# Per-half completion semaphores for the expert-output scatter-add into `out`

A Trainium2 kernel in raw Bass, reviewed for correctness before it was run.

## The reference

~~~python
import numpy as np
import jax
import jax.numpy as jnp
def _softmax(x, axis=-1):
    return jax.nn.softmax(x, axis=axis)
def _gelu(x):
    return jax.nn.gelu(x, approximate=True)
def _silu(x):
    return jax.nn.silu(x)
def _sigmoid(x):
    return jax.nn.sigmoid(x)
def _layernorm(x, axis=-1, eps=1e-05):
    m = jnp.mean(x, axis=axis, keepdims=True)
    v = jnp.var(x, axis=axis, keepdims=True)
    return (x - m) / jnp.sqrt(v + eps)
def _scatter_add(tgt, idx, src, axis=0):
    return tgt.at[idx].add(src)
def _segment_sum(src, seg, n):
    return jax.ops.segment_sum(src, seg, n)
kernel_name = 'mk_gps_d1_gnn_r8_dbdb60'
def setup_inputs(seed: int=0):
    np.random.seed(seed)
    _w = jnp.asarray
    def _rec_inputs():
        import jax
        import jax.numpy as jnp
        _gk = jax.random.key(seed)
        x = -6.415e-05 + 1 * jax.random.normal(jax.random.fold_in(_gk, 1), (1250, 1024), jnp.float32)
        src = jax.random.randint(jax.random.fold_in(_gk, 2), (20000,), 0, 1250, jnp.int32)
        dst = jnp.minimum((1250 * jax.random.uniform(jax.random.fold_in(_gk, 3), (20000,)) ** 2.0).astype(jnp.int32), 9999)
        _o = jnp.argsort(dst, stable=True)
        src = src[_o]
        dst = dst[_o]
        return (x, src, dst)
    x, src, dst = _rec_inputs()
    def _L0_gnn_setup():
        import jax, jax.numpy as jnp
        import numpy as np
        NEG_SLOPE = 0.1
        EPS = 1e-05
        key = jax.random.key(seed)
        k1, k2, k3, k4, k5 = jax.random.split(key, 5)
        N, E, DIN, DOUT = (1250, 20000, 1024, 1024)
        x = jax.random.normal(k1, (N, DIN), dtype=jnp.float32)
        W = jax.random.normal(k2, (DIN, DOUT), dtype=jnp.float32) * 0.02
        a = jax.random.normal(k3, (1, 2 * DOUT), dtype=jnp.float32) * 0.02
        src = jax.random.randint(k4, (E,), 0, N, dtype=jnp.int64)
        dst = jax.random.randint(k5, (E,), 0, N, dtype=jnp.int64)
        return {'x': x, 'W': W, 'a': a, 'src': src, 'dst': dst}
    _L0_gnn_all = _L0_gnn_setup()
    _L0_gnn_in = {k: v for k, v in _L0_gnn_all.items() if k in ('W', 'a')}
    del _L0_gnn_all
    def _L0_mix_setup():
        import jax, jax.numpy as jnp
        import numpy as np
        B, N, D = (4, 512, 1024)
        key = jax.random.key(seed)
        kx, kql, kqr, kk, kv = jax.random.split(key, 5)
        std = 1.0 / D
        return {'x': jax.random.normal(kx, (B, N, D), dtype=jnp.float32), 'w_query_left': jax.random.normal(kql, (D, D), dtype=jnp.float32) * std, 'w_query_right': jax.random.normal(kqr, (D, D), dtype=jnp.float32) * std, 'w_key': jax.random.normal(kk, (D, D), dtype=jnp.float32) * std, 'w_value': jax.random.normal(kv, (D, D), dtype=jnp.float32) * std}
    _L0_mix_all = _L0_mix_setup()
    _L0_mix_in = {k: v for k, v in _L0_mix_all.items() if k in ('w_query_left', 'w_query_right', 'w_key', 'w_value')}
    del _L0_mix_all
    def _L0_ffn_setup():
        import jax, jax.numpy as jnp
        import numpy as np
        B, S, D, E, K = (4, 256, 1024, 8, 2)
        EPS, W_THRES, TEMP = (0.0001, 0.1, 1.0)
        key = jax.random.key(seed)
        k1, k2, k3, k4, k5 = jax.random.split(key, 5)
        x = jax.random.normal(k1, (B, S, D), dtype=jnp.float32)
        gate_W = jax.random.normal(k2, (D, E), dtype=jnp.float32) * 0.02
        gate_b = jnp.zeros((E,), dtype=jnp.float32)
        expert_W = jax.random.normal(k3, (E, D, D), dtype=jnp.float32) * 0.02
        expert_b = jnp.zeros((E, D), dtype=jnp.float32)
        return {'x': x, 'gate_W': gate_W, 'gate_b': gate_b, 'expert_W': expert_W, 'expert_b': expert_b}
    _L0_ffn_all = _L0_ffn_setup()
    _L0_ffn_in = {k: v for k, v in _L0_ffn_all.items() if k in ('gate_W', 'gate_b', 'expert_W', 'expert_b')}
    del _L0_ffn_all
    return {'x': x, 'src': src, 'dst': dst, 'L0_gnn_W': _L0_gnn_in['W'], 'L0_gnn_a': _L0_gnn_in['a'], 'L0_mix_w_query_left': _L0_mix_in['w_query_left'], 'L0_mix_w_query_right': _L0_mix_in['w_query_right'], 'L0_mix_w_key': _L0_mix_in['w_key'], 'L0_mix_w_value': _L0_mix_in['w_value'], 'L0_ffn_gate_W': _L0_ffn_in['gate_W'], 'L0_ffn_gate_b': _L0_ffn_in['gate_b'], 'L0_ffn_expert_W': _L0_ffn_in['expert_W'], 'L0_ffn_expert_b': _L0_ffn_in['expert_b']}
def reference(x, src, dst, L0_gnn_W, L0_gnn_a, L0_mix_w_query_left, L0_mix_w_query_right, L0_mix_w_key, L0_mix_w_value, L0_ffn_gate_W, L0_ffn_gate_b, L0_ffn_expert_W, L0_ffn_expert_b):
    import jax
    import jax.numpy as jnp
    def _L0_gnn_ref(x, W, a, src, dst):
        import jax, jax.numpy as jnp
        import numpy as np
        NEG_SLOPE = 0.1
        EPS = 1e-05
        N = x.shape[0]
        d = W.shape[1]
        h = x @ W
        a_l, a_r = (a[0, :d], a[0, d:])
        al = h @ a_l
        ar = h @ a_r
        e = jnp.exp(-jax.nn.leaky_relu(al[src] + ar[dst], negative_slope=NEG_SLOPE))
        rowsum = jax.ops.segment_sum(e, src, num_segments=N)
        h_prime = jax.ops.segment_sum(e[:, None] * h[dst], src, num_segments=N)
        h_prime = h_prime / (rowsum[:, None] + EPS)
        return jax.nn.elu(h_prime)
    def _L0_mix_ref(x, w_query_left, w_query_right, w_key, w_value):
        import jax, jax.numpy as jnp
        import numpy as np
        B, N, D = (4, 512, 1024)
        query_left = jnp.einsum('bnd,de->bne', x, w_query_left)
        query_right = jnp.einsum('bnd,de->bne', x, w_query_right)
        key = jnp.einsum('bnd,de->bne', x, w_key)
        value = jnp.einsum('bnd,de->bne', x, w_value)
        query = query_left * query_right
        kv_attn = jnp.einsum('bnd,bne->bde', key, value)
        linear_attn = jnp.einsum('bnd,bde->bne', query, kv_attn)
        return linear_attn
    def _L0_ffn_ref(x, gate_W, gate_b, expert_W, expert_b):
        import jax, jax.numpy as jnp
        import numpy as np
        B, S, D, E, K = (4, 256, 1024, 8, 2)
        EPS, W_THRES, TEMP = (0.0001, 0.1, 1.0)
        scores = jnp.maximum((x @ gate_W + gate_b) / TEMP, EPS)
        p = jax.nn.softmax(scores, axis=-1)
        _, topk_idx = jax.lax.top_k(p, K)
        topk_mask = jax.nn.one_hot(topk_idx, E, dtype=p.dtype).sum(-2) > 0
        w = jnp.maximum(p, W_THRES)
        w_gather = jnp.take_along_axis(w, topk_idx, axis=-1)
        total = jax.lax.stop_gradient(w_gather.sum(-1, keepdims=True))
        w = w / total
        comb = jnp.where(topk_mask, w, jnp.zeros_like(w))
        y = jnp.einsum('bsd,edf->bsef', x, expert_W) + expert_b
        out = jnp.einsum('bsef,bse->bsf', y, comb) / K
        return out
    xn = _layernorm(x, axis=-1)
    x = x + _L0_gnn_ref(xn, L0_gnn_W, L0_gnn_a, src, dst) + _L0_mix_ref(xn[None], L0_mix_w_query_left, L0_mix_w_query_right, L0_mix_w_key, L0_mix_w_value)[0]
    x = x + _L0_ffn_ref(_layernorm(x, axis=-1)[None], L0_ffn_gate_W, L0_ffn_gate_b, L0_ffn_expert_W, L0_ffn_expert_b)[0]
    return x
_drawn_inputs = setup_inputs
def setup_inputs(seed=0):
    import zlib
    import numpy as np
    out = dict(_drawn_inputs(seed))
    spreads = {'L0_ffn_gate_b': (0.0, 0.592), 'L0_ffn_expert_b': (0.0, 0.8)}
    factors = {'L0_mix_w_query_left': 8.0,
     'L0_mix_w_query_right': 8.0,
     'L0_mix_w_key': 8.0,
     'L0_mix_w_value': 8.0,
     'L0_gnn_a': 8.0}
    for name, (base, spread) in spreads.items():
        noise = np.random.default_rng([zlib.crc32(name.encode()), seed]).standard_normal(out[name].shape)
        drawn = base * np.exp(spread * noise) if base else spread * noise
        out[name] = jnp.asarray(drawn.astype(out[name].dtype))
    for name, factor in factors.items():
        out[name] = (out[name] * factor).astype(out[name].dtype)
    return out
~~~

## The kernel before

This version passed the check below.

Parts that the change does not touch are left out, as marked.

~~~python
from contextlib import ExitStack
import concourse.bass as bass
from concourse import mybir
def gps_layer(nc, x, src, dst, gnn_W, gnn_a, w_ql, w_qr, w_key, w_value, gate_W, gate_b, expert_W, expert_b, out):
    f32, f32r = mybir.dt.float32, mybir.dt.float32r
    f16, bf16 = mybir.dt.float16, mybir.dt.bfloat16
    i32, i16, u8 = mybir.dt.int32, mybir.dt.int16, mybir.dt.uint8
    ALU, ACT, AX = mybir.AluOpType, mybir.ActivationFunctionType, mybir.AxisListType
    P = 128
    N, D = x.shape
    E = src.shape[0]
    NE = expert_b.shape[0]
    NT = (N + P - 1) // P
    KB = D // P
    HALF = 512
    NH = D // HALF
    MB = HALF // P
    ROWS = [min(P, N - t * P) for t in range(NT)]
    EP = 125
    EC = E // EP
    assert EP * EC == E
    NB = 7
    GSH = 8
    GS = 1 << GSH
    NGR = (N + GS - 1) // GS
    NBK = NGR * NT
    NC = (E + NBK * (P - 1)) // P
    NC = (NC + 15) // 16 * 16
    TB = 2
    NTK = NC // TB
    NEG_SLOPE, GNN_EPS, LN_EPS, GATE_EPS, W_THRES, TOPK = 0.1, 1e-5, 1e-5, 1e-4, 0.1, 2
    NBLK = (TOPK * N + NE * P) // P
    NSLOT = NBLK + 2
    AT_ONCE = 3
    F32_MAX = 3.4028234e38
    QC = []
# ... lines 37 to 39 left out
    QW = max(w for _, w in QC)
    assert sum(w for _, w in QC) == N and N % 2 == 0
    base = (nc.sbuf_base + 31) // 32 * 32
    RING, BIG, ACC, RAW, QT, SMALL = 0, 16384, 36864, 47104, 49152, 52224
    ctx = ExitStack()
    with ctx:
# ... lines 46 to 58 left out
        def sem(name):
            return ctx.enter_context(nc.semaphore(name))
# ... lines 61 to 67 left out
        UPPER = [sum(KB - i for i in range(m)) * P for m in range(KB)]
        NUP = UPPER[-1] + P
        LOWER = {}
# ... lines 71 to 73 left out
        NLOW = len(LOWER) * P
# ... lines 75 to 84 left out
        A = ACC
# ... lines 86 to 88 left out
        X = A + 6144
        qs = at("qs", X, [P, 3, QW])
        HR = 6
        HOT = X + 1664
# ... lines 93 to 95 left out
        CNT = A + 8960
# ... lines 97 to 106 left out
        TAIL = BIG + 2 * KB * N
# ... lines 108 to 118 left out
        HB = NT // 2
# ... lines 120 to 124 left out
        BS = 64
# ... lines 126 to 136 left out
        ATT_N = NT * P
# ... lines 138 to 157 left out
        EX = BIG + 3 * KB * D
# ... lines 159 to 167 left out
        G = RAW
# ... lines 169 to 206 left out
        YB = G
# ... lines 208 to 215 left out
        slot_e = gate("slot_e", [P, NSLOT])
        row_of = at("row_of", RAW + 2 * NT * NE, [P, NH, NSLOT], i32)
        assert NH * NSLOT <= NT * NE
        ident = small("ident", [P, P])
# ... lines 220 to 231 left out
        SH = small_at[0]
# ... lines 233 to 246 left out
        pad_t = at("pad_t", SH + 88, [P, 2, NE])
        out_seen = at("out_seen", SH + 104, [P, NE])
        al2 = small("al2", [P, NH, NT])
        ar2 = small("ar2", [P, NH, NT])
# ... lines 251 to 256 left out
        tok_now = small("tok_now", [P, 1], i32)
        row_put = small("row_put", [P, NH], i32)
        hexp = small("hexp", [P, 1])
        rank = small("rank", [P, NE])
        ps = ctx.enter_context(nc.psum_tensor("ps", [P, 8, HALF], f32))
        kv_d = nc.dram_tensor("kv_d", (D, D), f32).ap()
        mix_d = nc.dram_tensor("mix_d", (N, D), f32).ap()
        xn2_d = nc.dram_tensor("xn2_d", (N, D), f32).ap()
        h_d = nc.dram_tensor("h_d", (N, D), f32).ap()
        q_d = nc.dram_tensor("q_d", (D, N), f32).ap()
        al_d = nc.dram_tensor("al_d", (NT * P, 1), f32).ap()
        tab_d = nc.dram_tensor("tab_d", (P * NC, 1), i32).ap()
        def half(w, h):
            return w.rearrange("(k p) n -> p k n", p=P)[:, :, h * HALF:(h + 1) * HALF]
        CH = [half(w_value, 0), half(w_key, 0), half(w_key, 1), half(w_value, 1), half(w_key, 0), half(w_key, 1),
              half(gnn_W, 0), half(gnn_W, 1)]
        C_W, C_END = 6, 8
        NQ = 2 * KB
        def q_unit(i):
            return (w_ql, w_qr)[i % 2].rearrange("(k p) n -> p k n", p=P)[:, :, i // 2 * P:(i // 2 + 1) * P]
        UNITS = 4
# ... lines 278 to 281 left out
        G_PIECES = []
# ... lines 283 to 289 left out
        LOW_KEYS = list(LOWER)
        LOW_BANKS = [LOW_KEYS[i:i + 4] for i in range(0, len(LOW_KEYS), 4)]
# ... lines 292 to 315 left out
            return first["MIX"] + NH * t + h
        s_x = [sem(f"s_xt{t}") for t in range(NT)]
        s_raw = [sem(f"s_raw{i}") for i in range(2)]
        s_const, s_edges, s_a, s_gw = (sem(n) for n in ("s_const", "s_edges", "s_a", "s_gw"))
        s_xn, s_xhi, s_xlo = sem("s_xn"), sem("s_xhi"), sem("s_xlo")
        s_whi, s_wlo = sem("s_whi"), sem("s_wlo")
        s_full, s_free_act, s_free_dve = sem("s_full"), sem("s_free_act"), sem("s_free_dve")
        s_hi = sem("s_hi")
        s_kvs = [sem(f"s_kvs{i}") for i in range(4)]
        s_xn2 = sem("s_xn2")
        s_ms = [sem(f"s_ms{i}") for i in range(2)]
        s_hst = [sem(f"s_hst{i}") for i in range(4)]
        s_qs = [sem(f"s_qs{c}") for c in range(3)]
        s_q = [sem(f"s_q{i}") for i in range(3)]
        s_qhi, s_qlo = sem("s_qhi"), sem("s_qlo")
        s_kvu = [sem(f"s_kvu{i}") for i in range(2 * UNITS)]
        s_kvhi, s_kvlo = sem("s_kvhi"), sem("s_kvlo")
        s_al, s_alsum, s_ald = sem("s_al"), sem("s_alsum"), sem("s_ald")
        s_alb = [sem(f"s_alb{i}") for i in range(2)]
        s_hhi, s_hlo = sem("s_hhi"), sem("s_hlo")
        s_hot, s_counted, s_cadd, s_cz = sem("s_hot"), sem("s_counted"), sem("s_cadd"), sem("s_cz")
        s_tz0, s_tz, s_scat, s_tabr = sem("s_tz0"), sem("s_tz"), sem("s_scat"), sem("s_tabr")
        s_edge, s_in = sem("s_edge"), sem("s_in")
        s_off, s_offp, s_offi = sem("s_off"), sem("s_offp"), sem("s_offi")
        s_tri, s_tot, s_totp, s_pos = sem("s_tri"), sem("s_tot"), sem("s_totp"), sem("s_pos")
        s_z, s_e, s_att, s_atthi, s_attlo = sem("s_z"), sem("s_e"), sem("s_att"), sem("s_atthi"), sem("s_attlo")
        s_mx = [sem(f"s_mx{i}") for i in range(2)]
        s_part, s_sum = sem("s_part"), sem("s_sum")
        s_rsum, s_x2, s_xm = sem("s_rsum"), sem("s_x2"), sem("s_xm")
        s_x2s = [sem(f"s_x2s{i}") for i in range(2)]
        s_var, s_sd = sem("s_var"), sem("s_sd")
        s_xn2d = [sem(f"s_xn2d{i}") for i in range(2)]
        s_gate_used, s_gate, s_gexp = sem("s_gate_used"), sem("s_gate"), sem("s_gexp")
        s_tri2, s_gtot, s_gtotp, s_toks, s_tokp, s_route = (sem(n) for n in (
            "s_tri2", "s_gtot", "s_gtotp", "s_toks", "s_tokp", "s_route"))
        s_er = [sem(f"s_er{k}") for k in range(KB)]
        s_wtab, s_wsum, s_wslot = sem("s_wtab"), sem("s_wsum"), sem("s_wslot")
        s_bias = [sem(f"s_bias{i}") for i in range(2)]
        s_ehi, s_elo = sem("s_ehi"), sem("s_elo")
        s_gx, s_tok, s_tr, s_lhi, s_llo, s_mm, s_ye = (sem(n) for n in (
            "s_gx", "s_tok", "s_tr", "s_lhi", "s_llo", "s_mm", "s_ye"))
        s_passed = sem("s_passed")
        s_put, s_sum2, s_sc = sem("s_put"), sem("s_sum2"), sem("s_sc")
        s_gpos, s_non, s_nonp, s_pre, s_padt, s_pad, s_padp, s_rows, s_step = (sem(n) for n in (
            "s_gpos", "s_non", "s_nonp", "s_pre", "s_padt", "s_pad", "s_padp", "s_rows", "s_step"))
        s_chain = sem("s_chain")
        s_pool = sem("s_pool")
        block = ctx.enter_context(nc.Block())
        ring_free = {2: first["T0"] + KB, 3: first["KV0"] + 4, 4: first["KV0"] + KB, 5: first["T1"] + KB,
                     6: first["KV1"] + 4, 7: first["KV1"] + KB}
        GNN_END = gnn_job[NT - 1] + 3
        def tick_slots(j):
            per_job = 2
            return range(min(NTK, per_job * max(0, j - 2)), min(NTK, per_job * max(0, j - 1)))
        SPLITS = {("T", 0): {2: 1, 4: 1, 5: 1, 6: 1}, ("KV", 0): {0: 2, 1: 1, 2: 1, 4: 2, 5: 1, 6: 1},
                  ("T", 1): {1: 1, 2: 1, 3: 1, 4: 1}, ("KV", 1): {0: 2, 1: 1, 2: 1, 4: 2, 5: 1, 6: 1}}
        LOADS = [2, 0, 1, 1, 2, 0, 1, 1]
        def splits(stage, h, m):
            return SPLITS[stage, h].get(m, 0)
        TICK_JOBS = 2 + (NTK + 1) // 2
        assert TICK_JOBS <= 3 * NQ + 2 * NH * 2
        @block.sync
        def _(sp):
            def load_unit(u):
                c, r = divmod(u, UNITS)
                if u >= 2:
                    sp.wait_ge(s_wlo, u - 1)
                sp.dma_start(w_raw[:, u % 2], CH[c][:, 2 * r:2 * r + 2, :]).then_inc(s_raw[u % 2], 16)
            for t in range(NT):
                sp.dma_start(acc[0:ROWS[t], t, :], x[t * P:t * P + ROWS[t], :]).then_inc(s_x[t], 16)
                if t == 0:
                    sp.dma_start(src_i[0:EP, :], src.rearrange("(p c) -> p c", c=EC)).then_inc(s_edges, 16)
                    sp.dma_start(dst_i[0:EP, :], dst.rearrange("(p c) -> p c", c=EC)).then_inc(s_edges, 16)
            sp.wait_ge(s_tz0, 1)
            sp.dma_start(tab_d.rearrange("(p c) o -> p (c o)", c=NC), tab_0[:, :]).then_inc(s_tz, 16)
            def load_x(tiles):
                for t in tiles:
                    sp.dma_start(acc[0:ROWS[t], t, :], x[t * P:t * P + ROWS[t], :]).then_inc(s_x[t], 16)
            u = 0
            while u < 2 * UNITS + 2:
                load_unit(u)
                u += 1
            for h in range(NH):
                for m in range(KB):
                    if h == 1 and m == 0:
# ... lines 401 to 474 left out
            for s in s_ms:
                sp.wait_ge(s, 16 * NT)
            for t in range(NT + 1):
                if t + 2 < NT:
                    sp.wait_ge(s_z, t + 1)
                    sp.dma_start(al_bc[:, t % 2, :], al_d[(t + 2) * P:(t + 3) * P, :].rearrange("p o -> o p").partition_broadcast(P)).then_inc(s_alb[t % 2], 16)
                if t < NT:
                    if t >= 2:
                        sp.wait_ge(s_x2s[t % 2], 16 * (t // 2))
                    sp.dma_start(mix_in[0:ROWS[t], t % 2, :], mix_d[t * P:t * P + ROWS[t], :]).then_inc(s_mx[t % 2], 16)
                    sp.dma_start(x_in[0:ROWS[t], t % 2, :], x[t * P:t * P + ROWS[t], :]).then_inc(s_mx[t % 2], 16)
                if t == 0:
                    sp.dma_start(gw[:, :, :], gate_W.rearrange("(k p) e -> p k e", p=P)).then_inc(s_gw, 16)
                    sp.dma_start(gb[:, :], gate_b.rearrange("(o e) -> o e", o=1).partition_broadcast(P)).then_inc(s_gw, 16)
                if t >= 1:
                    i = t - 1
                    sp.wait_ge(s_xn2, NT + i + 1)
                    sp.dma_start(xn2_d[i * P:i * P + ROWS[i], :], xn2[0:ROWS[i], i % 2, :]).then_inc(s_xn2d[i % 2], 16)
                    sp.dma_start(out[i * P:i * P + ROWS[i], :], x_in[0:ROWS[i], i % 2, :]).then_inc(s_x2s[i % 2], 16)
            def load_expert(e, running=None):
                for k in range(KB):
                    if running is not None and k == AT_ONCE:
                        sp.wait_ge(s_gx, first_block[running] * 16 + 32)
                    if e >= 1:
                        sp.wait_ge(s_elo, KB * (e - 1) + k + 1)
                    sp.dma_start(e_raw[k][:, :], expert_W[e, k * P:(k + 1) * P, :]).then_inc(s_er[k], 16)
            def load_bias(e):
                sp.dma_start(bias[:, e % 2, :], expert_b[e:e + 1, :].partition_broadcast(P)).then_inc(s_bias[e % 2], 16)
            sp.wait_ge(s_x2, NT)
            sp.wait_ge(s_full, GNN_END)
            load_expert(0)
            load_bias(0)
            load_bias(1)
            load_expert(1)
            sp.wait_ge(s_route, 1)
            first_block = [sp.value_load(bounds[0:1, e:e + 1], min_val=0, max_val=NBLK) for e in range(NE + 1)]
            for e in range(NE - 1):
                if e + 2 < NE:
                    load_expert(e + 2, running=e)
                if e >= 1:
                    sp.wait_ge(s_ye, first_block[e] * 2 + 2)
                    load_bias(e + 1)
            sp.wait_ge(s_sc, first_block[NE] * 32 + 16)
            sp.sem_inc(s_passed, 1)
            for i in range(2):
                sp.wait_ge(s_x2s[i], 16 * (NT // 2))
        @block.gpsimd
        def _(pool):
            nc.gpsimd.memset(ident[:, :], 0.0).then_inc(s_pool, 1)
            nc.gpsimd.memset(ones[:, :], 1.0).then_inc(s_const, 1)
            pool.wait_ge(s_pool, 1)
            nc.gpsimd.affine_select(out=ident[:, :], in_=ident[:, :], compare_op=ALU.not_equal, fill=1.0,
                                    base=0, pattern=[[-1, P]], channel_multiplier=1).then_inc(s_const, 1)
            nc.gpsimd.iota(rank[:, :], [[-1, NE]], base=NE, channel_multiplier=0,
                           allow_small_or_imprecise_dtypes=True).then_inc(s_const, 1)
            nc.gpsimd.memset(tab_0[:, :], 0).then_inc(s_tz0, 1)
            nc.gpsimd.memset(hexp[:, :], -0.5).then_inc(s_pool, 1)
            e_ = slice(0, EP)
            pool.wait_ge(s_edge, 1)
            for g in range(NGR):
                for b in range(g * NT, (g + 1) * NT):
                    last = nc.gpsimd.tensor_scalar(in8[e_, b, :], bk_f[e_, :], float(b), None, ALU.is_equal)
                last.then_inc(s_in, 1)
            pool.wait_ge(s_full, NB)
            nc.gpsimd.memset(tri[:, :], 0.0).then_inc(s_pool, 1)
            pool.wait_ge(s_pool, 3)
            nc.gpsimd.affine_select(out=tri[:, :], in_=tri[:, :], compare_op=ALU.is_ge, fill=1.0,
                                    base=0, pattern=[[-1, P]], channel_multiplier=1).then_inc(s_tri, 1)
            nc.gpsimd.iota(chunk_no[:, :], [[P, 2]], base=0, channel_multiplier=1,
                           allow_small_or_imprecise_dtypes=True).then_inc(s_tri, 1)
            pool.wait_ge(s_tz, 16)
            pool.wait_ge(s_pos, 1)
            for j in range(EC):
                nc.gpsimd.indirect_dma_start(out=tab_d, out_offset=bass.IndirectOffsetOnAxis(ap=addr_i[0:EP, j:j + 1], axis=0),
                                             in_=val_i[0:EP, j:j + 1], in_offset=None).then_inc(s_scat, 16)
            nc.gpsimd.iota(iota_g[:, :], [[1, GS]], base=1, channel_multiplier=0,
                           allow_small_or_imprecise_dtypes=True).then_inc(s_cz, 1)
            pool.wait_ge(s_wlo, UNITS * C_END)
            pool.wait_ge(s_alsum, 1)
            nc.gpsimd.memset(cnt[:, :, :, :].rearrange("p g t s -> p (g t s)").bitcast(f32), 0.0).then_inc(s_cz, 1)
            def sum_tiles(t):
                pool.wait_ge(s_att, t + 1)
                if t >= 2:
                    pool.wait_ge(s_full, gnn_job[t - 2] + 3)
                if t == 0:
# ... lines 560 to 562 left out
                z, o, half_t = att[t % 2], att_sum[:, t % 2, :], NT // 2
                nc.gpsimd.tensor_tensor(att_part[:, :, :], z[:, 0:half_t, :], z[:, half_t:NT, :], ALU.add).then_inc(s_part, 1)
                pool.wait_ge(s_part, 3 * t + 1)
                nc.gpsimd.tensor_tensor(att_part[:, 0:2, :], att_part[:, 0:2, :], att_part[:, 2:4, :], ALU.add).then_inc(s_part, 1)
                pool.wait_ge(s_part, 3 * t + 2)
                nc.gpsimd.tensor_tensor(att_part[:, 0, :], att_part[:, 0, :], att_part[:, 1, :], ALU.add).then_inc(s_part, 1)
                pool.wait_ge(s_part, 3 * t + 3)
                nc.gpsimd.tensor_tensor(o, att_part[:, 0, :], att_part[:, 4, :], ALU.add).then_inc(s_sum, 1)
            sum_tiles(0)
            for t in range(NT + 2):
                if t >= 2:
                    pool.wait_ge(s_var, NT + t - 1)
                    nc.gpsimd.tensor_tensor(nt2[:, :], mv[:, 1:2], hexp[:, :], ALU.pow).then_inc(s_sd, 1)
                if t + 1 < NT:
                    sum_tiles(t + 1)
                if 1 <= t <= NT:
                    i = t - 1
                    pool.wait_ge(s_mx[i % 2], 32 * (i // 2 + 1))
                    v = x_in[0:ROWS[i], i % 2, :]
                    nc.gpsimd.tensor_tensor(v, v, mix_in[0:ROWS[i], i % 2, :], ALU.add).then_inc(s_xm, 1)
            pool.wait_ge(s_att, NT)
            nc.gpsimd.memset(tri2[:, :], 0.0).then_inc(s_pool, 1)
            pool.wait_ge(s_pool, 4)
            nc.gpsimd.affine_select(out=tri2[:, :], in_=tri2[:, :], compare_op=ALU.is_ge, fill=1.0,
                                    base=0, pattern=[[-1, P]], channel_multiplier=1).then_inc(s_tri2, 1)
            nc.gpsimd.iota(tok[:, :], [[P, NT]], base=0, channel_multiplier=1,
                           allow_small_or_imprecise_dtypes=True).then_inc(s_tri2, 1)
            nc.gpsimd.iota(io16[:, :], [[1, P]], base=0, channel_multiplier=0,
                           allow_small_or_imprecise_dtypes=True).then_inc(s_tri2, 1)
            for i in range(2):
                pool.wait_ge(s_xn2d[i], 16 * (NT // 2))
                pool.wait_ge(s_x2s[i], 16 * (NT // 2))
            steps = [0]
            def step(i):
                steps[0] += 1
                i.then_inc(s_step, 1)
                pool.wait_ge(s_step, steps[0])
            def over_two(v):
                return v.unsqueeze(1).to_broadcast([P, 2, NE])
            G = nc.gpsimd
            pool.wait_ge(s_gpos, 1)
            step(G.tensor_scalar(last_p[:, :], g_cum[:, :], -1.0, float(P), ALU.add, ALU.mult))
            G.tensor_scalar(last_b[:, :], g_cum[:, :], -1.0, None, ALU.add)
            step(G.tensor_tensor(pad_in[:, :, :], g_pos[:, 0:2, :], over_two(last_p[:, :]), ALU.subtract))
            step(G.tensor_scalar(pad_in[:, :, :], pad_in[:, :, :], 0.0, -1.0, ALU.is_ge, ALU.mult))
            step(G.tensor_tensor(pad_in[:, :, :], pad_in[:, :, :], g_mask[:, 0:2, :], ALU.mult))
            step(G.tensor_scalar(pad_in[:, :, :], pad_in[:, :, :], 1.0, None, ALU.add))
            G.tensor_tensor(pad_n[:, :], pad_in[:, 0, :], pad_in[:, 1, :], ALU.add).then_inc(s_non, 1)
            pool.wait_ge(s_route, 1)
            def gather(i):
                nc.gpsimd.tensor_copy(tok_now[:, :], tok_of[:, bass.ds(i, 1)]).then_inc(s_tok, 1)
                pool.wait_ge(s_tok, i + 1)
                pool.sem_inc(s_passed, 1)
                nc.gpsimd.indirect_dma_start(out=gx[:, :], out_offset=None, in_=xn2_d,
                                             in_offset=bass.IndirectOffsetOnAxis(ap=tok_now[:, :], axis=0)).then_inc(s_gx, 16)
            gather(0)
            pool.wait_ge(s_pre, 1)
            step(G.tensor_tensor(pad_at[:, 0, :], pad_pre[:, :], pad_0[:, :], ALU.add))
            step(G.tensor_tensor(pad_at[:, 0, :], pad_at[:, 0, :], last_p[:, :], ALU.subtract))
            step(G.tensor_tensor(pad_at[:, 1, :], pad_at[:, 0, :], pad_in[:, 0, :], ALU.add))
            step(G.tensor_scalar(pad_ok[:, :, :], pad_at[:, :, :], float(P), None, ALU.is_lt))
            step(G.tensor_tensor(pad_ok[:, :, :], pad_ok[:, :, :], pad_in[:, :, :], ALU.mult))
            G.tensor_tensor(pad_t[:, :, :], pad_ok[:, :, :], tokv[:, 0:2].unsqueeze(2).to_broadcast([P, 2, NE]),
                            ALU.mult).then_inc(s_padt, 1)
            blocks = pool.value_load(bounds[0:1, NE:NE + 1], min_val=NE, max_val=NBLK)
            pool.wait_ge(s_tr, 2)
            gather(1)
            pool.wait_ge(s_rows, NH)
            pool.dma_start(out_seen[:, :], out[0:P, 0:NE]).then_inc(s_sc, 16)
            with pool.Fori(0, blocks) as i:
                pool.wait_ge(s_tr, i * 2 + 4)
                gather(i + 2)
                pool.wait_ge(s_sc, i * 32 + 16)
                pool.sem_inc(s_passed, 1)
                nc.gpsimd.tensor_copy(row_put[:, :].unsqueeze(2), row_of[:, :, bass.ds(i, 1)]).then_inc(s_put, 1)
                pool.wait_ge(s_put, i + 1)
                pool.sem_inc(s_passed, 1)
                for h in range(NH):
                    c = slice(h * HALF, (h + 1) * HALF)
                    pool.wait_ge(s_sum2, i * 2 + (2 + h))
                    pool.sem_inc(s_passed, 1)
                    nc.gpsimd.indirect_dma_start(out=out.rearrange("n (h c) -> (n h) c", h=NH),
                                                 out_offset=bass.IndirectOffsetOnAxis(ap=row_put[:, h:h + 1], axis=0),
                                                 in_=y[:, c], in_offset=None, compute_op=ALU.add).then_inc(s_sc, 16)
            pool.wait_ge(s_gx, blocks * 16 + 32)
            pool.sem_inc(s_passed, 1)
        @block.scalar
        def _(act):
            def split_hi(u):
                c, r = divmod(u, UNITS)
                act.wait_ge(s_raw[u % 2], 16 * (u // 2 + 1))
                if c >= 2 and r == 0 and c in ring_free:
                    act.wait_ge(s_full, ring_free[c])
                nc.scalar.copy(w_hi[c % 2][:, 2 * r:2 * r + 2, :], w_raw[:, u % 2]).then_inc(s_whi, 1)
            def evac(n, dst_ap, rows=P, cols=HALF):
                act.wait_ge(s_full, n + 1)
                i = nc.scalar.copy(dst_ap, ps[0:rows, n % NB, 0:cols])
                if owner[n] == "act":
                    i.then_inc(s_free_act, 1)
                else:
                    i.then_inc(s_hi, 1)
            act.wait_ge(s_const, 3)
            for t in range(NT + 1):
                if t < NT:
                    act.wait_ge(s_var, t + 1)
                    nc.scalar.activation(sdx[0:ROWS[t], t % 2:t % 2 + 1], mvx[0:ROWS[t], t % 2, 1:2], ACT.Sqrt).then_inc(s_sd, 1)
                if t >= 1:
                    act.wait_ge(s_xn, t)
                    nc.scalar.copy(xn_hi[0:ROWS[t - 1], t - 1, :], acc[0:ROWS[t - 1], t - 1, :]).then_inc(s_xhi, 1)
            u = 0
            for _ in range(2):
                split_hi(u)
                u += 1
            for i, (m, lo, w) in enumerate(G_PIECES):
                off = UPPER[m] + lo - m * P
                evac(first["G"] + i, gu_hi[:, off:off + w], cols=w)
                if i == NB - 1:
                    for _ in range(2):
                        split_hi(u)
                        u += 1
            for i, keys in enumerate(LOW_BANKS):
                evac(first["LOW"] + 2 * i, gl_hi[:, LOWER[keys[0]]:LOWER[keys[0]] + len(keys) * P], cols=len(keys) * P)
            for h in range(NH):
                for m in range(KB):
                    if h == 1 and m == 0:
                        act.wait_ge(s_full, first["KV0"] + KB)
# ... lines 689 to 809 left out
            act.wait_ge(s_route, 1)
            first_block = [act.value_load(bounds[0:1, e:e + 1], min_val=0, max_val=NBLK) for e in range(NE + 1)]
            for g in range(2):
                block_hi(0, g)
            for e in range(NE):
                if e + 1 < NE:
                    if e >= 1:
                        act.wait_ge(s_mm, first_block[e] * 3)
                    expert_hi(e + 1)
                with act.Fori(first_block[e], first_block[e + 1]) as i:
                    act.wait_ge(s_mm, i * 3 + 2)
                    block_hi(i + 1, 0)
# ... lines 822 to 824 left out
        def _(dve):
# ... lines 826 to 877 left out
            V = nc.vector
# ... lines 879 to 912 left out
            def bucket_places():
# ... lines 914 to 920 left out
                link(V.scalar_tensor_tensor(place0[:, :].rearrange("p (g t) -> p g t", t=NT),
                                            place0[:, :].rearrange("p (g t) -> p g t", t=NT), -1.0, ends[:, :, 0:NT],
                                            ALU.add, ALU.subtract))
                link(V.tensor_tensor(below[:, :, :], chunk_no[:, :].unsqueeze(2).to_broadcast([P, 2, NBK]),
                                     gb_cum[:, :].unsqueeze(1).to_broadcast([P, 2, NBK]), ALU.is_ge))
                link(V.tensor_reduce(off_f[:, :], below[:, :, :], AX.X, ALU.add))
                V.tensor_scalar(off_f[:, :], off_f[:, :], float(NBK - 1), float(GS), ALU.min, ALU.mult).then_inc(s_off, 1)
            def edge_places(v):
                b = slice(v * HB, (v + 1) * HB)
                o = place_sum if v == 0 else place
                if v == 1:
                    dve.wait_ge(s_tz, 16)
                link(V.tensor_tensor(o[e_, :, :], run8[e_, b, :], place0[e_, b].unsqueeze(2).to_broadcast([EP, HB, EC]), ALU.add))
                link(V.tensor_tensor(o[e_, :, :], o[e_, :, :], in8[e_, b, :], ALU.mult))
                if v >= 1:
# ... lines 936 to 1022 left out
            REGS = 8
# ... lines 1024 to 1035 left out
            def add(b, j):
# ... lines 1037 to 1049 left out
                flat = cnt[:, :, :, :].rearrange("p g t s -> p (g t s)")
                o = flat[:, bass.ds(offset["now"][q % REGS], GS)]
                V.tensor_tensor(o, ps[:, 7, j * GS:(j + 1) * GS], o, ALU.add).then_inc(s_cadd, 1)
            def ticks_start(j):
# ... lines 1054 to 1089 left out
            def scores(t):
# ... lines 1091 to 1094 left out
                if t >= 2:
                    dve.wait_ge(s_atthi, t - 1)
                    dve.wait_ge(s_attlo, t - 1)
                    dve.wait_ge(s_sum, t - 1)
                link(nc.vector.tensor_tensor(z, al_bc[:, t % 2, :].unsqueeze(1).to_broadcast([P, NT, P]),
                                             ar[:, :].unsqueeze(2).to_broadcast([P, NT, P]), ALU.add))
                nc.vector.scalar_tensor_tensor(z, z, NEG_SLOPE, z, ALU.mult, ALU.max).then_inc(s_z, 1)
            def weights(t):
# ... lines 1103 to 1179 left out
            def over_experts(v):
                return v.unsqueeze(2).to_broadcast([P, NT, NE])
            def over_tiles(v):
                return v.unsqueeze(1).to_broadcast([P, NT, NE])
            if ROWS[-1] == P:
                link(V.tensor_copy(sc[:, :, :], gps))
# ... lines 1186 to 1188 left out
            S = sc[:, :, :]
# ... lines 1190 to 1205 left out
            link(V.tensor_tensor(g_in[:, :, :], g_mask[:, :, :].rearrange("p t e -> p e t"),
                                 valid[:, :].unsqueeze(1).to_broadcast([P, NE, NT]), ALU.mult))
            flat2 = g_in[:, :, :].rearrange("p a b -> p (a b)")
            link(V.tensor_tensor_scan(g_run[:, :, :].rearrange("p a b -> p (a b)"), flat2, flat2, 0.0, ALU.add, ALU.max))
# ... lines 1210 to 1238 left out
            for c in range(2):
                C2 = slice(c * NT, (c + 1) * NT)
                V.tensor_tensor(tok_r[:, C2, :], io16[:, :].unsqueeze(1).to_broadcast([P, NT, P]),
                                p_lo[:, c, :].unsqueeze(2).to_broadcast([P, NT, P]), ALU.is_equal)
                link(V.tensor_tensor(tok_s[:, C2, :], io16[:, 0:NSLOT].unsqueeze(1).to_broadcast([P, NT, NSLOT]),
                                     p_hi[:, c, :].unsqueeze(2).to_broadcast([P, NT, NSLOT]), ALU.is_equal))
                V.tensor_tensor(tok_c[:, C2, :], tok_s[:, C2, :], tokv[:, :].unsqueeze(2).to_broadcast([P, NT, NSLOT]),
                                ALU.mult).then_inc(s_toks, 1)
            dve.wait_ge(s_tokp, 1)
            link(V.tensor_scalar(slot_f[:, :], ps[:, 7, 0:NSLOT], -1.0, None, ALU.add))
            V.tensor_scalar(tok_of[:, :], slot_f[:, :], 0.0, None, ALU.max).then_inc(s_route, 1)
            dve.sem_inc(s_ye, 2)
            dve.sem_inc(s_sum2, 1)
            def expert_lo(e, rows=range(KB)):
                for k in rows:
# ... lines 1254 to 1273 left out
            link(last)
            link(V.tensor_copy(w_part[:, 0, :], w12[:, :]))
            link(V.tensor_tensor(w_rest[:, :], w12[:, :], w_part[:, 0, :], ALU.subtract))
            link(V.tensor_copy(w_part[:, 1, :], w_rest[:, :]))
            link(V.tensor_tensor(w_rest[:, :], w_rest[:, :], w_part[:, 1, :], ALU.subtract))
            link(V.tensor_copy(w_part[:, 2, :], w_rest[:, :]))
            for j in range(3):
                last = V.tensor_tensor(tok_w[:, :, j, :], tok_s[:, :, :],
                                       w_part[:, j, :].unsqueeze(2).to_broadcast([P, 2 * NT, NSLOT]), ALU.mult)
            last.then_inc(s_wtab, 1)
            dve.wait_ge(s_padt, 1)
            V.tensor_tensor(last_c[:, :, :], io16[:, 0:NSLOT].unsqueeze(1).to_broadcast([P, NE, NSLOT]),
                            last_b[:, :].unsqueeze(2).to_broadcast([P, NE, NSLOT]), ALU.is_equal)
            link(V.tensor_tensor(pad_r[:, :, :, :].rearrange("p t e s -> p (t e) s"), io16[:, :].unsqueeze(1).to_broadcast([P, 2 * NE, P]),
                                 pad_at[:, :, :].rearrange("p t e -> p (t e)").unsqueeze(2).to_broadcast([P, 2 * NE, P]), ALU.is_equal))
            for c in range(2):
                last = V.tensor_tensor(pad_c[:, c, :, :], last_c[:, :, :], pad_t[:, c, :].unsqueeze(2).to_broadcast([P, NE, NSLOT]), ALU.mult)
            last.then_inc(s_pad, 1)
            expert_lo(0, range(0, 1))
            block_lo(0, 0)
            expert_lo(0, range(1, MB + 1))
            block_lo(0, 1)
            expert_lo(0, range(MB + 1, KB))
            dve.wait_ge(s_padp, 1)
            link(V.tensor_tensor(slot_f[:, :], ps[:, 6, 64:64 + NSLOT], slot_f[:, :], ALU.add))
            for h in range(NH):
                V.tensor_scalar(row_of[:, h, :], slot_f[:, :], float(NH), float(h), ALU.mult, ALU.add).then_inc(s_rows, 1)
            dve.wait_ge(s_wsum, 1)
            V.tensor_reduce(w_slot[:, :], ps[:, 7, 0:3 * NSLOT].rearrange("p (j s) -> p s j", j=3), AX.X, ALU.add).then_inc(s_wslot, 1)
            first_block = [dve.value_load(bounds[0:1, e:e + 1], min_val=0, max_val=NBLK) for e in range(NE + 1)]
            for e in range(NE):
                if e + 1 < NE:
                    expert_lo(e + 1)
                dve.wait_ge(s_bias[e % 2], 16 * (e // 2 + 1))
                with dve.Fori(first_block[e], first_block[e + 1]) as i:
                    dve.wait_ge(s_sum2, i * 2 + 1)
                    for h in range(NH):
                        c = slice(h * HALF, (h + 1) * HALF)
                        dve.wait_ge(s_mm, i * 3 + (1 + 2 * h))
                        V.tensor_tensor(yb[:, c], ps[:, h, :], bias[:, e % 2, c], ALU.add).then_inc(s_ye, 1)
                        if h == 0:
                            block_lo(i + 1, 0)
                            dve.wait_ge(s_sc, i * 32 + 16)
                        dve.wait_ge(s_ye, i * 2 + (3 + h))
                        V.tensor_scalar(y[:, c], yb[:, c], w_slot[:, bass.ds(i, 1)], None, ALU.mult).then_inc(s_sum2, 1)
                        if h == 1:
                            block_lo(i + 1, 1)
        @block.tensor
        def _(pe):
            def bank_free(n):
                if n >= NB:
                    pe.wait_ge(*released(n - NB))
            def chunk_ready(c):
                pe.wait_ge(s_wlo, UNITS * (c + 1))
            def three(o, lh, ll, rh, rl, k, last_k):
                nc.tensor.matmul(o, lh, rh, start=(k == 0), stop=False)
                nc.tensor.matmul(o, lh, rl, start=False, stop=False)
                return nc.tensor.matmul(o, ll, rh, start=False, stop=(k == last_k))
            def gram_piece(i, t):
                m, lo, w = G_PIECES[i]
                r = ROWS[t]
                a, b = (v[0:r, t, m * P:(m + 1) * P] for v in (xn_hi, xn_lo))
                c, d = (v[0:r, t, lo:lo + w] for v in (xn_hi, xn_lo))
                last = three(ps[:, i % NB, 0:w], a, b, c, d, t, NT - 1)
                if t == NT - 1:
                    last.then_inc(s_full, 1)
            for t in range(NT):
                pe.wait_ge(s_xlo, t + 1)
                for i in range(NB):
                    gram_piece(i, t)
            for i in range(NB, len(G_PIECES)):
                bank_free(i)
                for t in range(NT):
                    gram_piece(i, t)
            def bucket_totals():
                pe.wait_ge(s_tot, 1)
                nc.tensor.matmul(ps[:, 7, 0:NBK], tri[0:EP, :], tot[0:EP, :], start=True, stop=True)
                nc.tensor.matmul(ps[:, 7, NBK:2 * NBK], ones[0:EP, :], tot[0:EP, :], start=True, stop=True).then_inc(s_totp, 1)
            pe.wait_ge(s_const, 3)
            for i, keys in enumerate(LOW_BANKS):
                for part, (g, n) in enumerate(((gu_hi, first["LOW"] + 2 * i), (gu_lo, first["LOW"] + 2 * i + 1))):
                    bank_free(n)
                    if i == 0:
                        pe.wait_ge(s_free_dve, released(first["G"] + len(G_PIECES) - 1)[1])
                    if i == len(LOW_BANKS) - 1 and part == 0:
# ... lines 1359 to 1515 left out
            pe.wait_ge(s_route, 1)
            first_block = [pe.value_load(bounds[0:1, e:e + 1], min_val=0, max_val=NBLK) for e in range(NE + 1)]
            pe.wait_ge(s_gx, 16)
            for g in range(2):
# ... lines 1520 to 1531 left out
            for e in range(NE):
                with pe.Fori(first_block[e], first_block[e + 1]) as i:
                    for h in range(NH):
                        c = slice(h * HALF, (h + 1) * HALF)
# ... lines 1536 to 1550 left out
_INS = ["x", "src", "dst", "L0_gnn_W", "L0_gnn_a", "L0_mix_w_query_left", "L0_mix_w_query_right", "L0_mix_w_key",
        "L0_mix_w_value", "L0_ffn_gate_W", "L0_ffn_gate_b", "L0_ffn_expert_W", "L0_ffn_expert_b"]
def kernel(**inputs):
# ... lines 1554 to 1558 left out
    for name in _INS:
        a = np.ascontiguousarray(inputs[name])
        arrays["in_" + name] = a
        args.append(nc.dram_tensor("in_" + name, a.shape, mybir.dt.from_np(a.dtype), kind="ExternalInput").ap())
    y = nc.dram_tensor("out_0", inputs["x"].shape, mybir.dt.float32, kind="ExternalOutput").ap()
# ... lines 1564 to 1567 left out
~~~

## The change

The FFN loop adds each block's two 512-column halves into `out` with two accumulating scatter DMAs, which so far shared one completion semaphore. The change gives each half its own semaphore, its own seed DMA and its own copy of the row indices. Half 0 of the next block can then reuse `y[:, 0:512]` and `row_put[:, 0:1]` as soon as its own scatter has landed, without waiting for half 1. The aim is more overlap between scaling on the vector engine and the scatters.

~~~diff
--- before.py
+++ after.py
@@ -354,9 +354,9 @@
         s_ehi, s_elo = sem("s_ehi"), sem("s_elo")
         s_gx, s_tok, s_tr, s_lhi, s_llo, s_mm, s_ye = (sem(n) for n in (
             "s_gx", "s_tok", "s_tr", "s_lhi", "s_llo", "s_mm", "s_ye"))
         s_passed = sem("s_passed")
-        s_put, s_sum2, s_sc = sem("s_put"), sem("s_sum2"), sem("s_sc")
+        s_put, s_sum2, s_sc = sem("s_put"), sem("s_sum2"), [sem(f"s_sc{h}") for h in range(2)]
         s_gpos, s_non, s_nonp, s_pre, s_padt, s_pad, s_padp, s_rows, s_step = (sem(n) for n in (
             "s_gpos", "s_non", "s_nonp", "s_pre", "s_padt", "s_pad", "s_padp", "s_rows", "s_step"))
         s_chain = sem("s_chain")
         s_pool = sem("s_pool")
@@ -513,9 +513,10 @@
                     load_expert(e + 2, running=e)
                 if e >= 1:
                     sp.wait_ge(s_ye, first_block[e] * 2 + 2)
                     load_bias(e + 1)
-            sp.wait_ge(s_sc, first_block[NE] * 32 + 16)
+            for h in range(NH):
+                sp.wait_ge(s_sc[h], first_block[NE] * 16 + 16)
             sp.sem_inc(s_passed, 1)
             for i in range(2):
                 sp.wait_ge(s_x2s[i], 16 * (NT // 2))
         @block.gpsimd
@@ -627,24 +628,25 @@
             blocks = pool.value_load(bounds[0:1, NE:NE + 1], min_val=NE, max_val=NBLK)
             pool.wait_ge(s_tr, 2)
             gather(1)
             pool.wait_ge(s_rows, NH)
-            pool.dma_start(out_seen[:, :], out[0:P, 0:NE]).then_inc(s_sc, 16)
+            for h in range(NH):
+                pool.dma_start(out_seen[:, NE // NH * h:NE // NH * (h + 1)], out[0:P, NE // NH * h:NE // NH * (h + 1)]).then_inc(s_sc[h], 16)
             with pool.Fori(0, blocks) as i:
                 pool.wait_ge(s_tr, i * 2 + 4)
                 gather(i + 2)
-                pool.wait_ge(s_sc, i * 32 + 16)
-                pool.sem_inc(s_passed, 1)
-                nc.gpsimd.tensor_copy(row_put[:, :].unsqueeze(2), row_of[:, :, bass.ds(i, 1)]).then_inc(s_put, 1)
-                pool.wait_ge(s_put, i + 1)
-                pool.sem_inc(s_passed, 1)
                 for h in range(NH):
                     c = slice(h * HALF, (h + 1) * HALF)
+                    pool.wait_ge(s_sc[h], i * 16 + 16)
+                    pool.sem_inc(s_passed, 1)
+                    nc.gpsimd.tensor_copy(row_put[:, h:h + 1], row_of[:, h, bass.ds(i, 1)]).then_inc(s_put, 1)
                     pool.wait_ge(s_sum2, i * 2 + (2 + h))
+                    pool.sem_inc(s_passed, 1)
+                    pool.wait_ge(s_put, i * 2 + (1 + h))
                     pool.sem_inc(s_passed, 1)
                     nc.gpsimd.indirect_dma_start(out=out.rearrange("n (h c) -> (n h) c", h=NH),
                                                  out_offset=bass.IndirectOffsetOnAxis(ap=row_put[:, h:h + 1], axis=0),
-                                                 in_=y[:, c], in_offset=None, compute_op=ALU.add).then_inc(s_sc, 16)
+                                                 in_=y[:, c], in_offset=None, compute_op=ALU.add).then_inc(s_sc[h], 16)
             pool.wait_ge(s_gx, blocks * 16 + 32)
             pool.sem_inc(s_passed, 1)
         @block.scalar
         def _(act):
@@ -1312,9 +1314,9 @@
                         dve.wait_ge(s_mm, i * 3 + (1 + 2 * h))
                         V.tensor_tensor(yb[:, c], ps[:, h, :], bias[:, e % 2, c], ALU.add).then_inc(s_ye, 1)
                         if h == 0:
                             block_lo(i + 1, 0)
-                            dve.wait_ge(s_sc, i * 32 + 16)
+                        dve.wait_ge(s_sc[h], i * 16 + 16)
                         dve.wait_ge(s_ye, i * 2 + (3 + h))
                         V.tensor_scalar(y[:, c], yb[:, c], w_slot[:, bass.ds(i, 1)], None, ALU.mult).then_inc(s_sum2, 1)
                         if h == 1:
                             block_lo(i + 1, 1)
~~~

## The check

The check is the build for the chip, then a run in the instruction-level simulator with its race detector on. The run must end, and the outputs must be finite and agree with the reference within bounds. The ways it can end:

A. it passes
B. a data race: two accesses to the same memory (SBUF, PSUM or DRAM) that nothing orders, a PSUM bank conflict among them
C. a semaphore race: a wait that different increments can meet, or an increment or clear that is not ordered with a wait and can change what the wait sees
D. deadlock or hang: instructions wait on each other for ever, whether the build finds the cycle, the simulator stops, or the run times out
E. NaN or inf turns up in an output or on the way
F. wrong values: finite, but they differ from the reference by more than the check allows
G. a read of memory that was never written or still holds another tile's data, or an access out of bounds
H. the build refuses the kernel: no space, an operand or instruction that the hardware rules do not allow, or a check of the builder such as low-precision accumulation
I. the chip stops the program with an error

## The review, before the run

**`s_sc[h]` counts.** Each semaphore gets 16 from its seed DMA and 16 per trip. At trip i, `wait_ge(s_sc[h], i * 16 + 16)` therefore means that the seed and scatters 0..i-1 of that half have landed. Only one DMA per semaphore is ever in flight, so no partial counts mix. The sync engine's final waits, `first_block[NE] * 16 + 16` on both halves, match the totals. Safe.

**`s_put`.** There are now two increments per trip. The waits are `i * 2 + (1 + h)`: 1 and 2 at trip 0, 3 and 4 at trip 1. Safe.

**`s_sum2` and `s_ye`.** These are unchanged. `s_sum2` is seeded with 1 and reaches 2i+2+h after half h, which is the value the pool waits for. `s_ye` is seeded with 2 and reaches 2i+3+h. Safe.

**`y[:, c]`.** The vector engine now waits on `s_sc[h]` in both halves before its `tensor_scalar`. The scatter of half h waits on `s_sum2`. Write after read and read after write are both ordered. `yb` is still protected by `wait_ge(s_sum2, i * 2 + 1)`.

**`row_put`.** Column h is rewritten only after scatter i-1 of the same half has landed. The other scatter in flight reads the other 4-byte column. The [P, 1] copy has matching shapes and int32 on both sides.

**Scatter against scatter in `out`.** Trip i half 1 may now overlap trip i+1 half 0. Rows of the `(n h) c` view are 2·token+h, so the two never share bytes. The earlier version already let the two halves of one trip overlap. Same-half scatters are serialised by `s_sc[h]`, so read-modify-writes of one row stay ordered.

**Deadlock.** Trip i waits only on scatters of trip i-1, and the seeds are issued before the loop. No cycle was found. One extra semaphore brings the visible total to roughly 143 of the 256 on the core, of which some are reserved.

**The seed DMAs, which deserve the least trust.** The old code read `out[0:P, 0:NE]` once and waited for it before any scatter. The new code issues two reads. With NE = 8 and NH = 2, they are `out[0:P, 0:4]` on `s_sc[0]` and `out[0:P, 4:8]` on `s_sc[1]`. Both lie in columns 0..511, which belong to half 0. The split follows `NE // NH`, not `HALF`.

Trip 0, half 0 on the pool queue proceeds as follows:
- It waits for `s_sc[0] >= 16`, which covers only columns 0:4.
- It waits for `s_sum2 >= 2`. The vector engine reached that value after waiting on `s_sc[0]`, not `s_sc[1]`.
- It waits for `s_put >= 1`, its own copy.
- It then issues the accumulate scatter to `out[token, 0:512]`.

Nothing on that path has observed `s_sc[1]`. The first wait on it is in half 1, after this scatter has been issued. So the read of `out[0:128, 4:8]` is unordered with a write to the same columns. Block 0 very likely contains tokens below 128: expert 0's tokens come from all tiles, and padding comes from tiles 0 and 1 through `g_mask[:, 0:2, :]`.

Sharing the pool queue is no substitute. The Trainium skill's "DMA: Bandwidth & Descriptors" page says DMAs are not ordered by queue or engine, and that the dependent one needs a completion wait. The gathers do not help: `gather(1)` precedes the seeds, and no step before the scatter needs `gather(2)` to complete.

The values would survive. `out_seen` is never used, and in time the small read almost certainly finishes before the first expert product. The remaining question is whether the detector takes exact rows for an indirect scatter and treats one queue's DMAs as unordered. The old code's unordered same-trip scatters and its 160 unordered scatters into `tab_d` passed. That fits exact tracking, but also queue ordering or no tracking of indirect targets. The explicit `s_x2s` wait before `x_in` is reloaded on the same sync queue leans towards unordered.

**Numerics.** The addition order per element is unchanged, and no new uninitialised read appears.

A 0.33, B 0.58, C 0.03, D 0.02, E 0.005, F 0.015, G 0.005, H 0.01, I 0.005.

Forecast: B

## The result

The version failed with a data race.

~~~text
RaceCondition: Single-core race (core 0)
WRITE(out_0) without proper synchronization with prior op READ(out_0) that updates s_sc1 to 16, but this WRITE only waited on s_sc1 >= 0. Both are SDMA packets (numbered per (queue, engine) ring, over the whole run, in the order their producers registered them): prior is packets on SWDGE queue 0 (qPoolDynamic) engines 0,1,2,3,4,5,6,7,8,9,10,11,12,13,14,15 (#163 on engine 0); current is packet #165 on SWDGE queue 0 (qPoolDynamic) engine 2: one is a single packet on engine 2 and the other is sprayed over several engines, of which that one is not known to move, alone, the bytes both touch, so no  [cut]
Prior Instruction I-1693 :  PL DMACopy out=[dt.float32@out_seen_212_set+4:[[8, 128], [1, 4]]] in=[dt.float32@out_0_set+4:[[1024, 128], [1, 4]]] queue=qPoolDynamic mode=Copy oob_is_err=True cce_op=AluOpType.bypass single_packet=False ant_dge_precooked=False  update:S[s_sc1]+=16
Current Instruction I-1739 :  PL DMACopy out=[dt.float32@out_0_set:[[512, 2500], [1, 512]]] in=[dt.float32@y_143_set:[[1024, 128], [1, 512]], dt.int32@row_put_222_set:[[2, 128], [1, 1]], R[Pool_last_index_1737]] queue=qPoolDynamic mode=Copy oob_is_err=True cce_op=AluOpType.add single_packet=False ant_dge_precooked=False  update:S[s_sc0]+=16
Prior Instruction Traceback:
  File
~~~

## The repair

A later version passed the same check. Against the failing version:

~~~diff
--- before.py
+++ after.py
@@ -625,18 +625,20 @@
             step(G.tensor_tensor(pad_ok[:, :, :], pad_ok[:, :, :], pad_in[:, :, :], ALU.mult))
             G.tensor_tensor(pad_t[:, :, :], pad_ok[:, :, :], tokv[:, 0:2].unsqueeze(2).to_broadcast([P, 2, NE]),
                             ALU.mult).then_inc(s_padt, 1)
             blocks = pool.value_load(bounds[0:1, NE:NE + 1], min_val=NE, max_val=NBLK)
             pool.wait_ge(s_tr, 2)
             gather(1)
             pool.wait_ge(s_rows, NH)
             for h in range(NH):
                 pool.dma_start(out_seen[:, NE // NH * h:NE // NH * (h + 1)], out[0:P, NE // NH * h:NE // NH * (h + 1)]).then_inc(s_sc[h], 16)
+            for h in range(NH):
+                pool.wait_ge(s_sc[h], 16)
             with pool.Fori(0, blocks) as i:
                 pool.wait_ge(s_tr, i * 2 + 4)
                 gather(i + 2)
                 for h in range(NH):
                     c = slice(h * HALF, (h + 1) * HALF)
                     pool.wait_ge(s_sc[h], i * 16 + 16)
                     pool.sem_inc(s_passed, 1)
                     nc.gpsimd.tensor_copy(row_put[:, h:h + 1], row_of[:, h, bass.ds(i, 1)]).then_inc(s_put, 1)
                     pool.wait_ge(s_sum2, i * 2 + (2 + h))
~~~

## Why

The fault is in the seed reads and in where their completion is waited for. Before the change, one DMA read `out[0:P, 0:NE]` and signalled `s_sc`. The pool queue then ran `pool.wait_ge(s_sc, i * 32 + 16)` before either scatter of a trip.

The change made two seeds, each reading `out[0:P, NE // NH * h:NE // NH * (h + 1)]`. With NE = 8 and NH = 2 these are columns 0:4 on `s_sc[0]` and columns 4:8 on `s_sc[1]`. The scatters divide a row at `HALF` = 512. In the view `"n (h c) -> (n h) c"`, half 0 of a token is columns 0 to 511. Both seeds therefore read bytes that half 0 writes, although the second one signals half 1's semaphore.

In code order, the pool queue does the following:
1. It issues seed 0 (`s_sc[0]`) and seed 1 (`s_sc[1]`).
2. At trip 0, half 0, it waits for `s_sc[0]` to reach 16, for `s_sum2` to reach 2 and for `s_put` to reach 1.
3. It issues the half-0 scatter.
4. Only at trip 0, half 1, does it first wait on `s_sc[1]`.

The wait on `s_sum2` brings no knowledge of seed 1 either. The vector engine's half-0 scaling waits on `s_sc[0]`, and its own wait on `s_sc[1]` comes later, in half 1.

The message names this pair. The prior read is `in=[dt.float32@out_0_set+4:[[1024, 128], [1, 4]]]`, that is columns 4 to 7 of rows 0 to 127, with `update:S[s_sc1]+=16`. The current write is the accumulate (`cce_op=AluOpType.add`) from `y_143_set` at offset 0, with `update:S[s_sc0]+=16`, so it is half 0. It "only waited on s_sc1 >= 0". Every half-0 scatter after trip 0 follows trip 0's half-1 wait on the same queue, so the reported one belongs to trip 0.

Both DMAs use `qPoolDynamic`, and the checker did not accept the shared queue as order. Its stated ground, as far as it is printed, is that one is a single packet on engine 2 while the other is spread over several engines, and that engine 2 is not known to move, alone, the bytes both touch.

The repair adds `for h in range(NH): pool.wait_ge(s_sc[h], 16)` between the seeds and the loop. Every scatter is now issued after both reads have fully completed. That is a cure, because it adds the missing completion wait and does not hide the pair from the check. The wait on `s_sc[1]` is the one that matters. By the code, the added wait on `s_sc[0]` repeats what `pool.wait_ge(s_sc[h], i * 16 + 16)` already demands at trip 0, half 0. Keeping only the `s_sc[1]` wait was not run.

The rest of the change has no part in the fault. The per-half `row_put` copies, the `s_put` counts, the vector engine's waits and the sync engine's final waits stand unchanged in the passing version. Reading each seed from its own half, at `h * HALF`, would also make seed 1 disjoint from the half-0 scatter (not run).

The message is cut, so the checker's full rule for packets on one queue is not settled. Nor does the run show that the read ever returned altered bytes.

## On a chip

The pair is unordered on a chip too: the Trainium skill's "DMA: Bandwidth & Descriptors" page says nothing orders DMAs across the 16 engines and that sharing a queue is no substitute for the completion wait. The harm would be confined to stale or updated values in `out_seen`, which no line shown reads, and a plain read does not disturb the accumulate. So by the visible code `out` itself would likely come out right.

## The review in hindsight

The review named the cause and chose the right letter. The deciding step was to compare the two ways of splitting: "The split follows `NE // NH`, not `HALF`." It then listed the waits of trip 0's half 0 ahead of its scatter (not the earlier `s_tr` wait and the `s_tok` wait in `gather(2)`, which bring no order with seed 1 either) and concluded "Nothing on that path has observed `s_sc[1]`." Following `s_sum2` back to the vector engine closed an indirect route by which the order might have arrived.

It left 0.33 on a pass because it could not tell whether the checker takes exact rows for an indirect scatter, nor how it treats DMAs of one queue. On the second point the message, as far as it is printed, looks at which engines carry the packets.

## What to carry to other kernels

When one completion semaphore is split into several, list every DMA that signalled the old one and check which bytes each now touches. Order every later access that conflicts with one of those DMAs behind that DMA's completion; a wait on the semaphore it now signals, direct or through another engine, does this. A seed or dummy DMA that only starts a count still reads or writes memory: place it in the region its semaphore guards, or wait for all seeds before the first access that conflicts with one. Issuing both DMAs on one queue does not replace that wait where, as here, the bytes both touch are not known to move on the same engine in both.
